# A change to a kernel

A Trainium2 kernel in raw Bass. Each change is traced through the code before it is run; then its result is given, and at the end why.

## The inputs

The reference program's inputs, by name, type and shape:

~~~text
x: float32 [4, 512, 512]
ctx_512: float32 [4, 512, 128]
L0_xattn_W0: float32 [8, 128, 64]
L0_xattn_a_self0: float32 [8, 64]
L0_xattn_a_neigh0: float32 [8, 64]
L0_xattn_b0: float32 [8, 64]
L0_xattn_W1: float32 [8, 512, 64]
L0_xattn_a_self1: float32 [8, 64]
L0_xattn_a_neigh1: float32 [8, 64]
L0_xattn_b1: float32 [8, 64]
L0_ffn_gate_w: float32 [16, 512]
L0_ffn_expert_up_w: float32 [16, 704, 512]
L0_ffn_expert_down_w: float32 [16, 512, 352]
L0_ffn_shared_up_w: float32 [1408, 512]
L0_ffn_shared_down_w: float32 [512, 704]
~~~

## The kernel

This version passes the check below. Parts that the changes do not touch are left out, as marked.

~~~python
import concourse.bass as bass
from concourse import mybir
from contextlib import ExitStack
def gat_then_experts(nc, x, ctxT, W0, as0, an0, b0, W1, as1, an1, b1, gateT, experts, out):
    f32 = mybir.dt.float32
    ALU = mybir.AluOpType
    ACT = mybir.ActivationFunctionType
    AX = mybir.AxisListType
    i32 = mybir.dt.int32
    f32r = mybir.dt.float32r
    G, N, D = x.shape
    P = 128
    NC = N // P
    H, F_IN, O = W0.shape
    KC = D // P
    TT = G * NC
    R = H * NC
# ... lines 18 to 20 left out
    HP = H // 2
    FEAT = O + 1
# ... lines 23 to 25 left out
    UNITS = ((0, 0), (1, 0), (0, 1), (2, 0), (1, 1), (3, 0), (2, 1), (3, 1))
    NU = len(UNITS)
    TILES = NU * R
# ... lines 29 to 32 left out
    T = G * N
    E = gateT.shape[1]
# ... lines 35 to 38 left out
    DC = 3
    WL = experts.shape[2]
    I = (WL - DC * D) // (2 * KC)
    LASTD = I - (DC - 1) * P
    SS = SH * TT
    RS = T * TOPK // P + E - 1
    ALWAYS = T * TOPK // P
# ... lines 46 to 50 left out
    PADS = P
    UP = KC * 2 * I
    PIECES = ((0, UP // 2), (UP // 2, UP), (UP, WL))
    PARTS = len(PIECES)
    x_v = x.rearrange("g (c p) d -> p (g c) d", p=P)
    ctx = ExitStack()
    with ctx:
        def sb(name, shape, dt=f32):
            return ctx.enter_context(nc.sbuf_tensor(name, shape, dt))
        def pb(name, shape, dt=f32):
            return ctx.enter_context(nc.psum_tensor(name, shape, dt))
        def sem(name):
            return ctx.enter_context(nc.semaphore(name))
        x_sb = sb("x_sb", [P, TT, D])
        ctx_sb = sb("ctx_sb", [P, N])
        w0_sb = sb("w0_sb", [P, 1, H, O])
# ... lines 67 to 73 stand in the diff
            return attention[:, at[0] - cols:at[0]]
# ... lines 75 to 87 stand in the diff
        rstd = sb("rstd", [P, TT])
        FH = NC * H * FEAT
        def with_ones(ap):
            return ap.rearrange("p (c h o) -> p c h o", c=NC, h=H)
        mask_a = shared_space(NC * N).rearrange("p (c n) -> p c n", c=NC)
        feat_odd = with_ones(shared_space(FH))
        st_sb = sb("st_sb", [2 * H, N])
        scol = sb("scol", [P, 2, NC, H])
        minus_mean = sb("minus_mean", [P, TT])
        t_sb = sb("t_sb", [P, 2, N])
        ring = shared_space(RING * N).rearrange("p (s n) -> p s n", n=N)
        mx = sb("mx", [P, RING])
        rec = sb("rec", [P, 2, NC])
        eT = shared_space(RING_T * N).rearrange("p (s c q) -> p s c q", s=RING_T, c=NC)
        w1_products = w_stage[:, WL:WL + 2 * KC * H * O].rearrange("p (n k m) -> p n k m", n=2, k=KC)
        mask_c = w_stage[:, WL:WL + NC * N].rearrange("p (c n) -> p c n", c=NC)
        masks = (mask_a, mask_b, mask_c, mask_a)
        pos = sb("pos", [P, N])
        neg = sb("neg", [P, N])
        t_rows = nc.dram_tensor("t_rows", [2, H, N], f32, kind="Internal").ap()
        with nc.sbuf_tensor("tri", [P, P], f32) as tri:
            pass
        tri_r = sb("tri_r", [P, P], f32r)
        with nc.sbuf_tensor("ones", [P, P], f32) as ones:
            pass
# ... lines 113 to 118 left out
        gate_sb = sb("gate_sb", [P, KC, E])
        xg = sb("xg", [P, 2, D])
        with nc.sbuf_tensor("feat_even", [P, FH], f32) as feat_even:
            pass
# ... lines 123 to 125 left out
        xT_hi = sb("xT_hi", [P, 2, KC, P], f32r)
        xT_lo = sb("xT_lo", [P, 2, KC, P], f32r)
        feat_end = sb("feat_end", [P, FH - 4 * KC * P])
# ... lines 129 to 145 left out
        with nc.sbuf_tensor("sq", [P, E, E], f32) as sq:
            pass
# ... lines 148 to 160 left out
        ENTRY = H * O // 2
# ... lines 162 to 175 left out
        sidx = sb("sidx", [P, 2], i32)
        sg = sb("sg", [P, I])
        hid = sb("hid", [P, I])
        hidT_hi = sb("hidT_hi", [P, DC, P], f32r)
        hidT_lo = sb("hidT_lo", [P, DC, P], f32r)
        up_sb = pos[:, 0:I]
# ... lines 182 to 188 stand in the diff
        def graph_rows(rows, g):
            return rows[g * N:(g + 1) * N, :].rearrange("(c p) d -> p c d", p=P)
        LATE_AT, SOFTMAX_AT, COUNTS_AT, ENTERS_AT = 3, 8, 14, 19
        GATHER_AT = (28, 28, 29, 30)
        tr_ps = pb("tr_ps", [P, 2, NC, P])
        o_ps = pb("o_ps", [P, 2, N])
        f_ps = pb("f_ps", [P, NC, H * O])
        z_ps = f_ps[:, 0:2, :]
        t_ps = f_ps[:, 2, :]
        prep_ps = f_ps[:, 3, :]
# ... lines 199 to 201 left out
        first_step, end_step = [0] * (NU + 1), [0] * (NU + 1)
        norm_step = {}
        for u in range(NU + 1):
            first_step[u] = end_step[u - 1] if u else 0
            if u - 1 in NORM_IN:
                norm_step[NORM_IN[u - 1]] = first_step[u]
                first_step[u] += NORM_STEPS
# ... lines 209 to 218 stand in the diff
            if n < SS and n % 2 == 0:
                return tr_ps[:, part, :, :].rearrange("p c q -> p (c q)")[:, 0:I]
            return o_ps[:, part, 0:I]
        def hidden_ps(a, b):
            return f_ps[:, 0, a * P:b * P].rearrange("p (c q) -> p c q", q=P)
        w0_in = sem("w0_in")
        a1_in = sem("a1_in")
# ... lines 226 to 231 stand in the diff
        t_out = sem("t_out")
        t_in = [sem(f"t_in{i}") for i in range(2)]
        setup_pool = sem("setup_pool")
        consts = sem("consts")
        ones_set = sem("ones_set")
        setup_dve = sem("setup_dve")
# ... lines 238 to 242 left out
        prep_done = sem("prep_done")
        prep_copied = sem("prep_copied")
# ... lines 245 to 268 left out
        pads_out = sem("pads_out")
# ... lines 270 to 284 left out
        raw_in = [sem(f"raw_in{p}") for p in range(PARTS)]
        hi_ready = sem("hi_ready")
        lo_ready = sem("lo_ready")
# ... lines 288 to 297 left out
        sp_waited, pool_waited, dve_waited, pe_waited = [sem(f"{n}_waited") for n in ("sp", "pool", "dve", "pe")]
        block = ctx.enter_context(nc.Block())
        @block.sync
        def _(sp):
            def load_graph(g):
                sp.dma_start(x_sb[:, NC * g:NC * (g + 1), :], x_v[:, NC * g:NC * (g + 1), :]).then_inc(x_in[g], 16)
            sp.dma_start(w0_sb[:, 0, :, :], W0.rearrange("h f o -> f h o")).then_inc(w0_in, 16)
            for n, a in enumerate((as0, an0)):
                sp.dma_start(att_bc[:, n, :], a.rearrange("h o -> (h o)").partition_broadcast(P)).then_inc(w0_in, 16)
            sp.dma_start(ctx_sb[:], ctxT[0, :, :]).then_inc(ctx_in, 16)
            load_graph(0)
            for n, a in enumerate((as1, an1)):
                sp.dma_start(att_bc[:, 2 + n, :], a.rearrange("h o -> (h o)").partition_broadcast(P)).then_inc(a1_in, 16)
            def load_shared(u):
                for p, (a, b) in enumerate(PIECES):
                    if u:
                        sp.wait_ge(raw_in[p], 16 * u)
                    sp.dma_start(w_stage[:, u * WL + a:u * WL + b], experts[E + u, :, a:b]).then_inc(raw_in[p], 16)
            def load_context(g):
                sp.wait_ge(prep_done, end_step[unit_of[g - 1, 0]])
                sp.dma_start(ctx_sb[:], ctxT[g, :, :]).then_inc(ctx_in, 16)
            def rows_out(u):
                sp.wait_ge(prep_copied, first_step[u] + (1 if UNITS[u][1] == 0 else KC + 1))
                sp.dma_start(t_rows[u % 2], st_sb[H:2 * H, :]).then_inc(t_out, 16)
                sp.wait_ge(t_out, 16 * u + 16)
            def row_in(u, h):
                q = H * u + h
                if q >= 2:
                    sp.wait_ge(z_ready, NC * (q - 1))
                sp.dma_start(t_sb[:, q % 2, :], t_rows[u % 2, h, :].partition_broadcast(P)).then_inc(t_in[q % 2], 16)
            def store_sum(g):
                sp.wait_ge(x2_ready, HP * (g + 1))
                sp.dma_start(graph_rows(out, g), x_sb[:, NC * g:NC * (g + 1), :]).then_inc(x2_out[g], 16)
            def store_normal(g):
                sp.wait_ge(xn_ready, NC * (g + 1))
                sp.dma_start(graph_rows(xn_rows, g), x_sb[:, NC * g:NC * (g + 1), :]).then_inc(xn_out[g], 16)
            sp.wait_ge(wa_ready, 1)
            for n, a in enumerate((b0, b1)):
                sp.dma_start(att_bc[:, n, :], a.rearrange("h o -> (h o)").partition_broadcast(P)).then_inc(b_in, 16)
# ... lines 337 to 339 left out
            for k in range(KC):
                sp.dma_start(w1_sb[:, k, :, :], W1[:, k * P:(k + 1) * P, :].rearrange("h f o -> f h o")).then_inc(w1_in, 16)
            load_context(1)
            load_graph(1)
            for u in range(NU):
                for h in range(2 if u == 0 else 0, H):
                    row_in(u, h)
                    if u == 0 and h in (2, 3):
# ... lines 348 to 356 stand in the diff
                        store_sum(UNITS[u - 1][0])
                    if h == 6 and u + 1 < NU:
                        rows_out(u + 1)
                    if h == 7 and u >= 1 and UNITS[u - 1] in ((0, 1), (1, 1)):
                        store_normal(UNITS[u - 1][0])
                    if u == 2 and h == 5:
# ... lines 363 to 370 stand in the diff
                for p, (a, b) in enumerate(PIECES):
                    sp.wait_ge(raw_in[p], 16 * n)
                    sp.sem_inc(sp_waited, 1)
                    sp.wait_ge(lo_ready, PARTS * (n - 2) + p + 1)
                    sp.dma_start(w_stage[:, i * WL + a:i * WL + b],
                                 experts[bass.ds(e, 1), :, a:b].rearrange("a p w -> p (a w)")).then_inc(raw_in[p], 16)
            load_expert(0, 0, SH)
            store_normal(3)
            load_expert(1, 1, SH + 1)
            with sp.Fori(1, E // 2) as j:
# ... lines 381 to 383 left out
        def _(pool):
# ... lines 385 to 388 left out
            for ap in feats:
                nc.gpsimd.memset(ap[:, :, :, O:FEAT], 1.0).then_inc(ones_set, 1)
            nc.gpsimd.memset(ones[:], 1.0).then_inc(moe_set, 1)
            nc.gpsimd.memset(below[:], 1.0).then_inc(moe_set, 1)
            nc.gpsimd.memset(zrow[:], 0.0).then_inc(moe_consts, 1)
# ... lines 394 to 402 left out
            nc.gpsimd.iota(pad_row[:], pattern=[[1, 1]], base=T, channel_multiplier=1, **exact).then_inc(moe_consts, 1)
# ... lines 404 to 406 left out
                nc.gpsimd.tensor_scalar(ring[:, r % RING, :], ring[:, r % RING, :], -1.0, mx[:, r % RING:r % RING + 1],
                                        ALU.mult, ALU.add).then_inc(shifted, 1)
            def w1_product(i):
                if i == 0:
                    pool.wait_ge(a1_in, 32)
                    pool.wait_ge(w1_in, 16 * KC)
# ... lines 413 to 418 stand in the diff
                    return
                j = p % HP
                pool.wait_ge(elu_done, p + 1)
                xt = x_sb[:, NC * g:NC * (g + 1), j * P:(j + 1) * P]
                nc.gpsimd.tensor_tensor(xt, xt, values[p % 2], ALU.add).then_inc(x2_ready, 1)
            def add_bias(u, c):
                n = end_step[u] - NC + c
                pool.wait_ge(prep_copied, n + 1)
                if u == 0 and c == 0:
                    pool.wait_ge(b_in, 32)
                biased = feats[u % 2][:, c, :, 0:O]
                nc.gpsimd.tensor_tensor(biased, biased, att_bc[:, UNITS[u][1], :].rearrange("p (h o) -> p h o", h=H), ALU.add).then_inc(bias_added, 1)
# ... lines 431 to 437 left out
            def make_mask(g, i):
                if i == 0 and g == 1:
                    pool.wait_ge(inverse_ready, 1)
                if i == 0 and g == 2:
                    pool.wait_ge(wa1_ready, 2)
                if i == 0 and g == 3:
                    pool.wait_ge(e_ready, R * (unit_of[0, 1] + 1))
# ... lines 445 to 448 left out
            def first_split_low(n):
                p, a, b = SPLIT_COLS[n]
                pool.wait_ge(first_high, n + 1)
                low = nc.gpsimd.tensor_tensor(split[:, WL + a:WL + b], w_stage[:, a:b], split[:, a:b].bitcast(f32), ALU.subtract)
                if b == PIECES[p][1]:
                    low.then_inc(lo_ready, 1)
            def shared_x_low(t, i):
                pool.wait_ge(xT_ready, t + 1)
                nc.gpsimd.tensor_tensor(xT_lo[:, i, :, :], tile_T(t), xT_hi[:, i, :, :].bitcast(f32), ALU.subtract).then_inc(xT_split, 1)
            for c in range(NC):
                add_bias(0, c)
            for r in range(TILES + TAIL):
                if r < TILES:
                    from_max(r)
                u, at = (r - BIAS_LAG) // R + 1, (r - BIAS_LAG) % R
                if 1 <= u < NU and at in FEATURES_AT[UNITS[u][1]]:
                    add_bias(u, FEATURES_AT[UNITS[u][1]].index(at))
                for g, a in ((1, 25), (2, R + 8), (3, 3 * R + 8)):
                    if 0 <= r - a < NC + 2:
# ... lines 468 to 473 stand in the diff
                if r % 2 == 0 and 0 <= n < len(SPLIT_COLS):
                    first_split_low(n)
                if r in (TILES - 2, TILES - 1):
                    shared_x_low(r - TILES + 2, r - TILES + 2)
            def shared_gate(s):
                pool.wait_ge(silu_done, s + 1)
# ... lines 480 to 482 left out
            def shared_hidden_low(s):
                pool.wait_ge(hidT_ready, s + 1)
                nc.gpsimd.tensor_tensor(hidT_lo[:, 0:DC - 1, :], hidT[:, 0:DC - 1, :], hidT_hi[:, 0:DC - 1, :].bitcast(f32), ALU.subtract)
                nc.gpsimd.tensor_tensor(hidT_lo[0:LASTD, DC - 1, :], hidT[0:LASTD, DC - 1, :],
                                        hidT_hi[0:LASTD, DC - 1, :].bitcast(f32), ALU.subtract).then_inc(hidT_split, 1)
# ... lines 488 to 505 left out
            def gather(r, b, copies, turns):
# ... lines 507 to 510 left out
                nc.gpsimd.indirect_dma_start(slot_x[b], None, xn_rows, bass.IndirectOffsetOnAxis(ap=gidx[:, b:b + 1], axis=0),
                                             bounds_check=T + PADS - 1, oob_is_err=True).then_inc(xg_in[b], 16)
            def scatter(r, i, copies, first=False):
# ... lines 514 to 516 left out
                pool.wait_ge(idx_copied, copies)
                pool.wait_ge(y_ready, r + 2)
                pool.sem_inc(pool_waited, 1)
                nc.gpsimd.indirect_dma_start(out, bass.IndirectOffsetOnAxis(ap=sidx[:, i:i + 1], axis=0), y_sb[:, i, :], None,
                                             bounds_check=T + PADS - 1, oob_is_err=True, compute_op=ALU.add).then_inc(added, 16)
            for s in range(SS):
                shared_step(s)
# ... lines 524 to 530 stand in the diff
                        gather(b, b, b + 1, -1)
            shared_hidden_low(SS - 1)
            gather(GATHERS, 0, GATHERS + 1, 1)
            add_rows(TT - 2, 0)
            add_rows(TT - 1, 1)
            for i in range(2):
                pool.wait_ge(tile_out[i], 16 * (TT // 2))
# ... lines 538 to 560 left out
        def _(act):
# ... lines 562 to 564 left out
            def slope_row(q):
# ... lines 566 to 568 left out
                nc.scalar.activation(t_ps, t_sb[:, q % 2, :], ACT.Copy, scale=SLOPE).then_inc(slope_ready, 1)
# ... lines 570 to 574 left out
            def copy_terms(u):
                n = first_step[u] + (0 if UNITS[u][1] == 0 else KC)
                act.wait_ge(prep_done, n + 1)
                if u >= 1:
                    act.wait_ge(t_out, 16 * u)
                nc.scalar.activation(st_sb[:], prep_ps[0:2 * H, :], ACT.Copy).then_inc(prep_copied, 1)
            def copy_columns(u):
                n = first_step[u] + (1 if UNITS[u][1] == 0 else KC + 1)
                act.wait_ge(prep_done, n + 1)
                if u >= 2:
                    act.wait_ge(z_ready, R * (u - 1))
                turned_terms = prep_ps[:, 0:NC * 2 * H].rearrange("p (c h) -> p c h", c=NC)
                nc.scalar.activation(scol[:, u % 2, :, :], turned_terms[:, :, 0:H], ACT.Copy, scale=SLOPE - 1.0).then_inc(prep_copied, 1)
# ... lines 588 to 594 stand in the diff
                if u >= 2:
                    act.wait_ge(mixed, R * (u - 1))
                nc.scalar.activation(feats[u % 2][:, c, :, 0:O], prep_ps.rearrange("p (h o) -> p h o", h=H), ACT.Copy).then_inc(prep_copied, 1)
            def copy_normal(g, at):
                n = norm_step[g]
                if at in NORM_TURN_AT:
                    c = NORM_TURN_AT.index(at)
                    act.wait_ge(prep_done, n + c + 1)
                    act.wait_ge(xn_out[g], 16)
                    nc.scalar.activation(tile_T(NC * g + c), prep_ps.rearrange("p (k q) -> p k q", k=KC), ACT.Copy).then_inc(prep_copied, 1)
                if at == NORM_LOGITS_AT[-1]:
                    act.wait_ge(prep_done, n + NORM_STEPS)
                    nc.scalar.activation(score[:, NC * g:NC * (g + 1), :], prep_ps[:, 0:NC * E].rearrange("p (c e) -> p c e", c=NC),
                                         ACT.Copy).then_inc(prep_copied, 1)
            def first_split(at):
                n = (at - SPLIT_HIGH_AT) // 2
# ... lines 611 to 613 left out
                if n == 0:
                    act.wait_ge(prep_done, end_step[NU - 1])
                act.wait_ge(raw_in[p], 16)
                nc.scalar.activation(split[:, a:b], w_stage[:, a:b], ACT.Copy).then_inc(first_high, 1)
            def second_split(p):
# ... lines 619 to 622 left out
                nc.scalar.activation(split[:, 2 * WL + a:2 * WL + b], w_stage[:, WL + a:WL + b], ACT.Copy).then_inc(hi_ready, 1)
            def shared_x(t, i):
                nc.scalar.activation(xT_hi[:, i, :, :], tile_T(t), ACT.Copy).then_inc(xT_ready, 1)
            def prepare(u, at):
                l = UNITS[u][1]
                if l == 1 and at in TURNED_AT:
                    copy_turned_h(u, TURNED_AT.index(at))
                if at == TERMS_AT:
                    copy_terms(u)
                if at == TURN_AT:
                    copy_columns(u)
                if at in FEATURES_AT[l]:
                    copy_features(u, FEATURES_AT[l].index(at))
            def value_step(q):
                p, i = q // 2, q % 2
                act.wait_ge(rec_ready, q + 1)
                if p >= 2 and i == 0:
                    act.wait_ge(elu_done, p - 1)
                    if UNITS[(p - 2) // HP][1] == 1:
                        act.wait_ge(x2_ready, HP * UNITS[(p - 2) // HP][0] + (p - 2) % HP + 1)
                for c in range(NC):
                    last = nc.scalar.activation(values[p % 2][:, c, O * i:O * i + O], mix_ps(q)[:, c, 0:O], ACT.Copy, scale=rec[:, q % 2, c:c + 1])
# ... lines 645 to 657 left out
            slope_row(0)
            copy_features(0, 2)
            copy_features(0, 3)
            for r in range(TILES + TAIL):
                if r < TILES:
                    exp_step(r)
# ... lines 664 to 669 stand in the diff
                    copy_normal(NORM_IN[u - 1], at)
                if r % NC == 3 and (r + 5) // NC < TILES // NC:
                    slope_row((r + 5) // NC)
                if r % NC == 3 and 0 <= (r - 7) // NC < TILES // NC:
                    value_step((r - 7) // NC)
                if r % 8 == 4 and 0 <= (r - 12) // 8 < TILES // 8:
                    elu_exp_step((r - 12) // 8)
                if r >= R * (NU - 1):
                    first_split(r - R * (NU - 1))
                if r - R * (NU - 1) in SHARED_X_AT:
                    n = SHARED_X_AT.index(r - R * (NU - 1))
# ... lines 681 to 686 left out
            def split_high(i, p, unit):
                a, b = PIECES[p]
                act.wait_ge(raw_in[p], 16 * (unit + 1))
                nc.scalar.activation(split[:, bass.ds(i * 2 * WL + a, b - a)], w_stage[:, bass.ds(i * WL + a, b - a)], ACT.Copy).then_inc(hi_ready, 1)
# ... lines 691 to 693 left out
            def x_high(n, i):
                act.wait_ge(turned, n + 1 - TT + TURNS_FREE)
                nc.scalar.activation(xT_hi[:, i, :, :], tr_ps[:, i, :, :], ACT.Copy).then_inc(xT_ready, 1)
            def hidden_high(s):
                act.wait_ge(hid_turned, s + 1)
                nc.scalar.activation(hidT_hi[:, 0:DC - 1, :], hidden_ps(0, DC - 1), ACT.Copy)
                nc.scalar.activation(hidT_hi[0:LASTD, DC - 1, :], f_ps[0:LASTD, 0, (DC - 1) * P:DC * P], ACT.Copy).then_inc(hidT_ready, 1)
            def shared_silu(s):
# ... lines 702 to 705 left out
                nc.scalar.activation(up_sb, up_bank(s, 1), ACT.Copy).then_inc(silu_done, 1)
            def shared_hidden(s):
                act.wait_ge(hid_turned, s + 1)
                for out_, in_ in ((hidT, hidden_ps), (hidT_hi, hidden_ps)):
                    nc.scalar.activation(out_[:, 0:DC - 1, :], in_(0, DC - 1), ACT.Copy)
                    last = nc.scalar.activation(out_[0:LASTD, DC - 1, :], in_(DC - 1, DC)[0:LASTD].rearrange("p c q -> p (c q)"), ACT.Copy)
                last.then_inc(hidT_ready, 1)
            def shared_sum(t):
# ... lines 714 to 716 left out
                nc.scalar.activation(y_sb[:, t % 2, :], f_ps[:, 2, :], ACT.Copy).then_inc(sum_copied, 1)
            def copy_late(n):
                act.wait_ge(late_turned, n + 1)
                act.wait_ge(xn_out[LATE[1]], 16)
                nc.scalar.activation(tile_T(LATE[0] * NC + n), f_ps[:, 1, :].rearrange("p (k q) -> p k q", k=KC), ACT.Copy).then_inc(late_copied, 1)
# ... lines 722 to 775 left out
        def _(dve):
            made = [0]
            def then(ins):
                made[0] += 1
                ins.then_inc(setup_dve, 1)
                dve.wait_ge(setup_dve, made[0])
            dve.wait_ge(w0_in, 16 * 3)
            for n in range(2):
                then(nc.vector.tensor_tensor(prod[:], w0_sb[:, 0, :, :].rearrange("p h o -> p (h o)"), att_bc[:, n, :], ALU.mult))
                then(nc.vector.tensor_reduce(out=wa[:, 0, n * H:(n + 1) * H], in_=prod[:].rearrange("p (h o) -> p h o", h=H),
# ... lines 786 to 790 left out
            def deviation(a, b):
                for t in range(a, b):
                    last = nc.vector.bn_aggr(mv[:, t, :], stats[:, t, :])
                then(last)
# ... lines 795 to 799 left out
            def mask_normalize(g, c):
                t = NC * g + c
                nc.vector.tensor_scalar(masks[g][:, c, :], x_sb[:, t, :], mv[:, t, 0:1],
                                        rstd[:, t:t + 1], ALU.subtract, ALU.mult).then_inc(mask_step, 1)
# ... lines 804 to 811 left out
            def slope_step(r):
                u, h, c, q = r // R, r // NC % H, r % NC, r // NC
                if r % R == 0:
                    dve.wait_ge(prep_copied, first_step[u] + (2 if UNITS[u][1] == 0 else KC + 2))
# ... lines 816 to 821 left out
            def score_step(r):
                u, c, slot = r // R, r % NC, r % RING
                if r % R == 0:
                    dve.wait_ge(mask_step, 2 * NC * (UNITS[u][0] + 1))
# ... lines 826 to 828 left out
                nc.vector.tensor_tensor_reduce(
                    out=ring[:, slot, :], in0=z_ps[:, r % 2, :], in1=masks[UNITS[u][0]][:, c, :],
                    scale=1.0, scalar=3.0e38, op0=ALU.add, op1=ALU.min,
                    accum_out=mx[:, slot:slot + 1]).then_inc(e_ready, 1)
            def reciprocal_step(q):
# ... lines 834 to 836 left out
                nc.vector.reciprocal(rec[:, q % 2, :], mix_ps(q)[:, :, O]).then_inc(rec_ready, 1)
            def elu_step(p):
                u, j = p // HP, p % HP
                g, l = UNITS[u]
                dve.wait_ge(elu_exp, p + 1)
                if l == 0:
                    if g >= 1:
                        dve.wait_ge(prep_done, first_step[unit_of[g - 1, 1]] + j + 1)
                    out_ = h_sb[:, :, j * P:(j + 1) * P]
                else:
                    out_ = values[p % 2]
                nc.vector.scalar_tensor_tensor(out_, below_zero, -1.0, values[p % 2], ALU.add, ALU.max).then_inc(elu_done, 1)
            def sum_products(n):
                if n == 0:
# ... lines 851 to 856 stand in the diff
                last = nc.vector.bn_stats(stats[:, NC * g + c, :], x_sb[:, NC * g + c, :])
                if c == NC - 1:
                    then(last)
            def normal_deviation(g):
                a, b = NC * g, NC * (g + 1)
                for t in range(a, b):
                    last = nc.vector.bn_aggr(mv[:, t, :], stats[:, t, :])
                then(last)
                v, y, bits = newton[:, 0, a:b], rstd[:, a:b], newton[:, 1, a:b].bitcast(i32)
# ... lines 866 to 872 stand in the diff
                    then(nc.vector.scalar_tensor_tensor(y, w, 1.5, y, ALU.add, ALU.mult))
            def normalize(g, c):
                t = NC * g + c
                if c == 0:
                    dve.wait_ge(x2_out[g], 16)
                nc.vector.tensor_scalar(x_sb[:, t, :], x_sb[:, t, :], mv[:, t, 0:1], rstd[:, t:t + 1],
                                        ALU.subtract, ALU.mult).then_inc(xn_ready, 1)
# ... lines 880 to 889 left out
            then(last)
            deviation(0, NC)
            then(inverse_deviation(0, NC, 1))
            for i in range(NC + 2):
                make_mask(0, i)
            for r in range(TILES + TAIL):
# ... lines 896 to 901 left out
                    reciprocal_step((r - 8) // NC)
                if r % 8 == 2 and 0 <= (r - 18) // 8 < TILES // 8 - 1:
                    elu_step((r - 18) // 8)
                if 8 <= r < 8 + TT - NC:
                    last = statistics(r - 4)
                if r == 20:
                    then(last)
# ... lines 909 to 914 stand in the diff
                    normal_step(g, r - R * (unit_of[g, 1] + 1) - NORM_FROM)
                if r == TILES - 1:
                    for c in range(NC):
                        normal_statistics(2, c)
                    normal_deviation(2)
                    for c in range(NC):
                        normalize(2, c)
            steps = [0]
            def step(ins):
                steps[0] += 1
                ins.then_inc(route_step, 1)
                return steps[0]
            def after(n):
                dve.wait_ge(route_step, n)
            def wide(ap, n):
                return ap.unsqueeze(len(ap.shape)).to_broadcast(list(ap.shape) + [n])
            def second_low(p):
                a, b = PIECES[p]
                dve.wait_ge(hi_ready, p + 1)
                nc.vector.tensor_tensor(split[:, 3 * WL + a:3 * WL + b], w_stage[:, WL + a:WL + b],
                                        split[:, 2 * WL + a:2 * WL + b].bitcast(f32), ALU.subtract).then_inc(lo_ready, 1)
            second_low(0)
            for n in range(NC):
                if n == 2:
                    elu_step(TILES // 8 - 1)
                dve.wait_ge(late_turned, n + 1)
                if n == 0:
                    dve.wait_ge(xn_out[LATE[0]], 16)
                nc.vector.tensor_copy(tile_T(LATE[0] * NC + n), f_ps[:, n % 2, :].rearrange("p (k q) -> p k q", k=KC)).then_inc(late_copied, 1)
# ... lines 944 to 952 left out
            dve.wait_ge(prep_copied, first_step[NU])
# ... lines 954 to 956 left out
            nc.vector.tensor_tensor(score[:], logits, wide(rmax[:], E), ALU.subtract).then_inc(shift_done, 1)
# ... lines 958 to 1014 left out
            after(step(nc.vector.tensor_tensor(tok_k[:], wide(token[:], TOPK), row_f[:], ALU.subtract)))
            after(step(nc.vector.tensor_scalar(tok_k[:], tok_k[:], float(-T), None, ALU.add)))
            after(step(nc.vector.tensor_copy(w_hi[:], w_k[:])))
            after(step(nc.vector.tensor_tensor(w_lo[:], w_k[:], w_hi[:].bitcast(f32), ALU.subtract)))
# ... lines 1019 to 1067 left out
            def split_low(i, p, count_before):
                a, b = PIECES[p]
                dve.wait_ge(hi_ready, count_before - PARTS + p + 1)
                nc.vector.tensor_tensor(split[:, bass.ds((i * 2 + 1) * WL + a, b - a)], w_stage[:, bass.ds(i * WL + a, b - a)],
                                        split[:, bass.ds(i * 2 * WL + a, b - a)].bitcast(f32), ALU.subtract).then_inc(lo_ready, 1)
# ... lines 1073 to 1075 left out
            def x_low(r, i):
                dve.wait_ge(xT_ready, TT + r + 1)
                nc.vector.tensor_tensor(xT_lo[:, i, :, :], tr_ps[:, i, :, :], xT_hi[:, i, :, :].bitcast(f32), ALU.subtract).then_inc(xT_split, 1)
            def hidden_low(r):
                dve.wait_ge(hidT_ready, SS + r + 1)
                nc.vector.tensor_tensor(hidT_lo[:, 0:DC - 1, :], hidden_ps(0, DC - 1), hidT_hi[:, 0:DC - 1, :].bitcast(f32), ALU.subtract)
                nc.vector.tensor_tensor(hidT_lo[0:LASTD, DC - 1, :], f_ps[0:LASTD, 0, (DC - 1) * P:DC * P],
                                        hidT_hi[0:LASTD, DC - 1, :].bitcast(f32), ALU.subtract).then_inc(hidT_split, 1)
# ... lines 1084 to 1094 left out
            def slot(r, i, first=False):
# ... lines 1096 to 1101 left out
                with dve.If(new):
# ... lines 1103 to 1105 left out
                    pieces = PARTS * (SH + new)
# ... lines 1107 to 1116 left out
            split_low(0, 0, PARTS * SH)
            split_low(0, 1, PARTS * SH)
            x_low(0, 0)
            split_low(0, 2, PARTS * SH)
# ... lines 1121 to 1132 left out
        def _(pe):
# ... lines 1134 to 1142 left out
            def mix_step(r):
                u, h, c = r // R, r // NC % H, r % NC
                q = r // NC
                if r % R == 0:
# ... lines 1147 to 1156 left out
            def rows(w, k):
                return w[:, k, :, :].rearrange("p h o -> p (h o)")
            def bank_free(n):
                if n >= 1:
                    pe.wait_ge(prep_copied, n)
            def turn_h(u, k):
                n = first_step[u] + k
                pe.wait_ge(elu_done, HP * unit_of[UNITS[u][0], 0] + k + 1)
                bank_free(n)
                for c in range(NC):
                    last = nc.tensor.transpose(prep_ps[:, c * P:(c + 1) * P], h_sb[:, c, k * P:(k + 1) * P], ident[:])
                last.then_inc(prep_done, 1)
            def terms(u, k):
                g, l = UNITS[u]
                n = first_step[u] + (0 if l == 0 else KC)
                if k == 0:
# ... lines 1173 to 1185 stand in the diff
                n = first_step[u] + (1 if UNITS[u][1] == 0 else KC + 1)
                pe.wait_ge(prep_copied, n)
                for c in range(NC):
                    last = nc.tensor.transpose(prep_ps[:, c * 2 * H:(c + 1) * 2 * H], st_sb[:, c * P:(c + 1) * P], ident[0:2 * H, 0:2 * H])
                last.then_inc(prep_done, 1)
            def features(u, c, k):
                l = UNITS[u][1]
                n = end_step[u] - NC + c
                if k == 0:
                    bank_free(n)
                bank = prep_ps
# ... lines 1197 to 1203 stand in the diff
                for k in range(KC):
                    last = nc.tensor.matmul(f_ps[:, bank, n * E:(n + 1) * E], tile_T(t)[:, k, :], gate_sb[:, k, :],
                                            start=(k == 0), stop=(k == KC - 1))
                return last
            def normal(g, at):
                n = norm_step[g]
                if at in NORM_TURN_AT:
                    c = NORM_TURN_AT.index(at)
# ... lines 1212 to 1214 left out
                    for k in range(KC):
                        last = nc.tensor.transpose(prep_ps[:, k * P:(k + 1) * P], x_sb[:, t, k * P:(k + 1) * P], ident[:])
                    last.then_inc(prep_done, 1)
                if at in NORM_LOGITS_AT:
                    pair = NORM_LOGITS_AT.index(at)
# ... lines 1220 to 1224 left out
                    if pair == 1:
                        last.then_inc(prep_done, 1)
            def prepare(u, at):
                l = UNITS[u][1]
                if l == 0:
                    if at == TERMS_AT:
                        terms(u, 0)
                    if at in FEATURES_AT[0]:
                        features(u, FEATURES_AT[0].index(at), 0)
                else:
                    if at in TURNED_AT:
                        turn_h(u, TURNED_AT.index(at))
                    if at in (TERMS_AT - 1, TERMS_AT):
                        for k in range(2):
                            terms(u, 2 * (at - TERMS_AT + 1) + k)
                    if TURN_AT < at <= TURN_AT + NC * KC:
                        features(u, (at - TURN_AT - 1) // KC, (at - TURN_AT - 1) % KC)
                if at == TURN_AT:
# ... lines 1243 to 1249 left out
            for r in range(TILES):
                if r + AHEAD_T < TILES:
                    transpose_step(r + AHEAD_T)
                if r // R in NORM_IN:
                    normal(NORM_IN[r // R], r % R)
                if r // R + 1 < NU:
                    prepare(r // R + 1, r % R)
                mix_step(r)
            def late_turn(n):
                t = LATE[0] * NC + n
                pe.wait_ge(xn_ready, t + 1)
                bank = n % 2 if n < NC else 1
                if n >= 2:
                    pe.wait_ge(late_copied, n - 1 if n < NC else n)
                for k in range(KC):
                    last = nc.tensor.transpose(f_ps[:, bank, k * P:(k + 1) * P], x_sb[:, t, k * P:(k + 1) * P], ident[:])
                last.then_inc(late_turned, 1)
            def late_logit(n):
                pe.wait_ge(late_copied, n + 1)
                if n == 0:
                    pe.wait_ge(prep_copied, first_step[NU])
# ... lines 1271 to 1280 left out
            def enter(t, i, first=False, last=False):
                pe.wait_ge(entry_ready, t + 1)
                for k in range(TOPK):
                    done = nc.tensor.matmul(f_ps[:, 1, 0:ENTRY], row_hot[:, i, k, :], entry[:, i, k, :],
                                            start=(first and k == 0), stop=(last and k == TOPK - 1))
                done.then_inc(entered, 1)
            def turn(n, i, arrived, count, b=None):
                pe.wait_ge(arrived, count)
                rows_in = slot_x[i if b is None else b]
                for k in range(KC):
                    last = nc.tensor.transpose(tr_ps[:, i, k, :], rows_in[:, k * P:(k + 1) * P], ident[:])
                last.then_inc(turned, 1)
            def up(n, i, s, half):
# ... lines 1294 to 1296 left out
                for part in range(2):
                    for k in range(KC):
                        at = half * 2 * WL + (2 * k + part) * I
                        hi, lo = split[:, bass.ds(at, I)], split[:, bass.ds(at + WL, I)]
                        bank = up_bank(s if isinstance(s, int) else SS, part)
                        nc.tensor.matmul(bank, xT_hi[:, i, k, :], hi, start=(k == 0), stop=False)
                        nc.tensor.matmul(bank, xT_hi[:, i, k, :], lo, start=False, stop=False)
                        last = nc.tensor.matmul(bank, xT_lo[:, i, k, :], hi, start=False, stop=(k == KC - 1))
                last.then_inc(up_done, 1)
            def down(s, half, free, first=True, final=True, load=lambda: None):
# ... lines 1307 to 1309 left out
                for c in range(DC):
                    rows = P if c < DC - 1 else LASTD
                    at = half * 2 * WL + UP + c * D
                    if c == DC - 1:
                        loaded = load()
                    hi, lo = split[0:rows, bass.ds(at, D)], split[0:rows, bass.ds(at + WL, D)]
                    nc.tensor.matmul(f_ps[:, 2, :], hidT_hi[0:rows, c, :], hi, start=(first and c == 0), stop=False)
                    nc.tensor.matmul(f_ps[:, 2, :], hidT_hi[0:rows, c, :], lo, start=False, stop=False)
                    last = nc.tensor.matmul(f_ps[:, 2, :], hidT_lo[0:rows, c, :], hi, start=False, stop=(final and c == DC - 1))
                last.then_inc(down_done, 1)
                return loaded
            def turn_hidden(s):
                pe.wait_ge(hid_ready, s + 1)
                for c in range(DC):
                    rows = P if c < DC - 1 else LASTD
                    last = nc.tensor.transpose(f_ps[0:rows, 0, c * P:(c + 1) * P], hid[:, c * P:c * P + rows], ident[:])
# ... lines 1326 to 1344 left out
            pe.wait_ge(lo_ready, PARTS)
# ... lines 1346 to 1352 left out
            pe.wait_ge(lo_ready, PARTS * SH)
# ... lines 1354 to 1364 left out
            def routed_up(r, i, expert):
                pe.wait_ge(lo_ready, PARTS * (SH + expert) + PARTS - 1)
                up(TT + r, i, SS + r, expert % 2)
            def routed_down(r, expert, load=lambda: None):
                pe.wait_ge(lo_ready, PARTS * (SH + expert) + PARTS)
# ... lines 1370 to 1400 left out
def kernel(**inputs):
# ... lines 1402 to 1406 left out
    P, D, I, E = 128, 512, 352, 16
    def up_rows(w):
        return w.T.reshape(D // P, P, 2 * I).transpose(1, 0, 2).reshape(P, -1)
    def down_rows(w):
        full = np.zeros((3 * P, D), w.dtype)
        full[:I] = w.T
        return full.reshape(3, P, D).transpose(1, 0, 2).reshape(P, -1)
    units = [(a["expert_up_w"][e], a["expert_down_w"][e]) for e in range(E)]
    S = 2 * I
    for u in range(2):
        rows = slice(u * I, (u + 1) * I)
        units.append((np.concatenate([a["shared_up_w"][0:S][rows], a["shared_up_w"][S:2 * S][rows]]),
                      a["shared_down_w"][:, rows]))
    experts = np.stack([np.concatenate([up_rows(u), down_rows(d)], axis=1) for u, d in units])
    arrays = dict(zip(_IN, (a["x"], a["ctx_512"].transpose(0, 2, 1), a["W0"], a["a_self0"], a["a_neigh0"], a["b0"],
                            a["W1"], a["a_self1"], a["a_neigh1"], a["b1"], a["gate_w"].T, experts)))
# ... lines 1423 to 1425 left out
    T = a["x"].shape[0] * a["x"].shape[1]
    out = nc.dram_tensor("out_rows", (T + P, D), mybir.dt.float32, kind="ExternalOutput").ap()
    gat_then_experts(nc, *args, out)
    r = run_bass_kernel_spmd(nc, [{f"in_{n}": v for n, v in arrays.items()}], core_ids=[0])
    return r.results[0]["out_rows"][:T].reshape(a["x"].shape)
~~~

## The check

Each version is built for the chip and then run in the instruction-level simulator with its race detector on. The run must end, and the outputs must be finite and agree with the reference within bounds. A version can fail by a data race, a semaphore race, a deadlock, NaN or inf, wrong values, a read of memory that it has not written, or a refusal by the build. The simulator fills memory that was never written with NaN and refuses most reads of bytes that still belong to an earlier tile.

## Change 1, to the kernel above

~~~diff
--- before.py
+++ after.py
@@ -67,7 +67,9 @@
         with nc.sbuf_tensor("attention", [P, 4 * WL], f32) as attention:
             pass
         split = ctx.enter_context(nc.sbuf_tensor("split", [P, 4 * WL], f32r))
-        w_stage = sb("w_stage", [P, 2 * WL])
+        with nc.sbuf_tensor("w_stage", [P, 2 * WL], f32) as w_stage:
+            pass
+        w1_split = sb("w1_split", [P, 2 * WL], f32r)
         at = [0]
         def shared_space(cols):
             at[0] += cols
@@ -75,13 +77,18 @@
         w1_sb = shared_space(KC * H * O).rearrange("p (k h o) -> p k h o", k=KC, h=H)
         mask_b = shared_space(NC * N).rearrange("p (c n) -> p c n", c=NC)
         h_sb = shared_space(NC * H * O).rearrange("p (c m) -> p c m", c=NC)
-        hT = shared_space(KC * N).rearrange("p (c n) -> p c n", c=KC)
+        at[0] += KC * N
+        hT_hi = split[:, at[0] - KC * N:at[0]].rearrange("p (c n) -> p c n", c=KC)
+        hT_lo = split[:, 0:KC * N].rearrange("p (c n) -> p c n", c=KC)
+        w1_hi, w1_lo = [w1_split[:, a:a + KC * H * O].rearrange("p (k m) -> p k m", k=KC) for a in (0, KC * H * O)]
         at[0] = 2 * WL
         with nc.sbuf_tensor("att_bc", [P, 4, H * O], f32) as att_bc:
             pass
         entry = sb("entry", [P, 2, TOPK, H * O // 2], f32r)
         prod = sb("prod", [P, H * O])
         wa = sb("wa", [P, 1 + KC, 2 * H])
+        wa_hi = sb("wa_hi", [P, KC, 2 * H], f32r)
+        wa_lo = sb("wa_lo", [P, KC, 2 * H], f32r)
         ident = sb("ident", [P, P])
         stats = sb("stats", [P, TT, 6])
         mv = sb("mv", [P, TT, 2])
@@ -182,7 +189,7 @@
         hidT = neg[:, 0:DC * P].rearrange("p (c q) -> p c q", q=P)
         y_sb = t_sb
         slot_x = [xg[:, 0, :], xg[:, 1, :], x_sb[:, 0, :], x_sb[:, 1, :]]
-        zrow = sb("zrow", [PADS, D // 2])
+        zrow = sb("zrow", [PADS, D // 4])
         xn_rows = nc.dram_tensor("xn_rows", [T + PADS, D], f32, kind="Internal").ap()
         def tile_T(t):
             return x_sb[:, t, :].rearrange("p (k q) -> p k q", k=KC)
@@ -209,10 +216,10 @@
             end_step[u] = first_step[u] + (STEPS[UNITS[u][1]] if u < NU else 0)
         unit_of = {gl: u for u, gl in enumerate(UNITS)}
         NORM_TURN_AT, NORM_LOGITS_AT = (1, 3, 5, 7), (9, 10)
-        SPLIT_HIGH_AT, SPLIT_LOW_AT = 4, 12
-        SHARED_X_AT = (22, 24)
+        SPLIT_HIGH_AT, SPLIT_LOW_AT = 8, 16
+        SHARED_X_AT = (23, 25)
         SPLIT_COLS = [(p, c, min(c + N, b)) for p, (a, b) in enumerate(PIECES) for c in range(a, b, N)]
-        TERMS_AT, TURN_AT, TURNED_AT = 12, 13, (3, 5, 7, 9)
+        TERMS_AT, TURN_AT, TURNED_AT, TURNED_LOW = 12, 13, (1, 3, 5, 7), 6
         FEATURES_AT = ((16, 19, 22, 25), (17, 21, 25, 29))
         EVAC_LAG, BIAS_LAG = 2, 5
         def up_bank(n, part):
@@ -226,6 +233,10 @@
         b_in = sem("b_in")
         w1_in = sem("w1_in")
         products_ready = sem("products_ready")
+        w1_high = sem("w1_high")
+        w1_low = sem("w1_low")
+        turned_high = sem("turned_high")
+        wa1_split = sem("wa1_split")
         wa1_ready = sem("wa1_ready")
         x_in = [sem(f"x_in{g}") for g in range(G)]
         ctx_in = sem("ctx_in")
@@ -348,9 +359,10 @@
                         load_graph(h)
                     if h == 1 and u in (1, 3):
                         load_context((u + 1) // 2 + 1)
-                    if u == 1 and h == 3:
+                    if u == NU - 1 and h == 2:
+                        sp.wait_ge(prep_done, end_step[NU - 1])
                         load_shared(0)
-                    if u == NU - 1 and h == 3:
+                    if u == NU - 1 and h == 4:
                         sp.wait_ge(e_ready, R * (unit_of[2, 1] + 1))
                         load_shared(1)
                     if h == 5 and UNITS[u - 1] in ((0, 1), (1, 1), (2, 1)):
@@ -363,8 +375,8 @@
                         sp.dma_start(gate_sb[:], gateT.rearrange("(k p) e -> p k e", p=P)).then_inc(gate_in, 16)
                         sp.wait_ge(moe_consts, MC)
                         for rows in (xn_rows, out):
-                            for a in (0, D // 2):
-                                sp.dma_start(rows[T:T + PADS, a:a + D // 2], zrow[:]).then_inc(pads_out, 16)
+                            for a in range(0, D, D // 4):
+                                sp.dma_start(rows[T:T + PADS, a:a + D // 4], zrow[:]).then_inc(pads_out, 16)
             store_normal(2)
             store_sum(3)
             def load_expert(e, i, n):
@@ -413,6 +425,11 @@
                 k, n = i // 2, i % 2
                 nc.gpsimd.tensor_tensor(w1_products[:, n, k, :], w1_sb[:, k, :, :].rearrange("p h o -> p (h o)"), att_bc[:, 2 + n, :],
                                         ALU.mult).then_inc(products_ready, 1)
+            W1_LOW_AT = (17, 19, 21, 23)
+            def w1_low_part(k):
+                pool.wait_ge(w1_high, k + 1)
+                nc.gpsimd.tensor_tensor(w1_lo[:, k, :], w1_sb[:, k, :, :].rearrange("p h o -> p (h o)"), w1_hi[:, k, :].bitcast(f32),
+                                        ALU.subtract).then_inc(w1_low, 1)
             def add_residual(p):
                 g, l = UNITS[p // HP]
                 if l == 0:
@@ -468,6 +485,8 @@
                         make_mask(g, r - a)
                 if 8 <= r < 8 + 2 * KC:
                     w1_product(r - 8)
+                if r in W1_LOW_AT:
+                    w1_low_part(W1_LOW_AT.index(r))
                 if r % 8 == 3 and 0 <= (r - 19) // 8 < TILES // 8:
                     add_residual((r - 19) // 8)
                 n = (r - R * (NU - 1) - SPLIT_LOW_AT) // 2
@@ -524,7 +543,7 @@
                 if s == GATHER_AT[0]:
                     for g in range(G):
                         pool.wait_ge(xn_out[g], 16)
-                    pool.wait_ge(pads_out, 64)
+                    pool.wait_ge(pads_out, 128)
                     pool.wait_ge(tables_ready, 1)
                 for b in range(GATHERS):
                     if s == GATHER_AT[b]:
@@ -588,7 +607,10 @@
             def copy_turned_h(u, k):
                 n = first_step[u] + k
                 act.wait_ge(prep_done, n + 1)
-                nc.scalar.activation(hT[:, k, :], prep_ps, ACT.Copy).then_inc(prep_copied, 1)
+                nc.scalar.activation(hT_hi[:, k, :], prep_ps, ACT.Copy).then_inc(turned_high, 1)
+            def w1_high_part(k):
+                act.wait_ge(w1_in, 16 * KC)
+                nc.scalar.activation(w1_hi[:, k, :], w1_sb[:, k, :, :].rearrange("p h o -> p (h o)"), ACT.Copy).then_inc(w1_high, 1)
             def copy_features(u, c):
                 n = end_step[u] - NC + c
                 act.wait_ge(prep_done, n + 1)
@@ -664,6 +686,8 @@
                 if r == 0:
                     slope_row(1)
                 u, at = (r - EVAC_LAG) // R + 1, (r - EVAC_LAG) % R
+                if r in (10, 12, 14, 16):
+                    w1_high_part((r - 10) // 2)
                 if 1 <= u < NU:
                     prepare(u, at)
                 if u - 1 in NORM_IN:
@@ -851,6 +875,13 @@
                     dve.wait_ge(products_ready, 2 * KC)
                 nc.vector.tensor_reduce(out=wa[:, 1:1 + KC, n * H:(n + 1) * H], in_=w1_products[:, n, :, :].rearrange("p k (h o) -> p k h o", h=H),
                                         op=ALU.add, axis=AX.X, negate=True).then_inc(wa1_ready, 1)
+            def turned_low(u, k):
+                i = [v for v in range(u) if UNITS[v][1] == 1]
+                dve.wait_ge(turned_high, KC * len(i) + k + 1)
+                if u == unit_of[0, 1] and k == 0:
+                    dve.wait_ge(products_ready, 2 * KC)
+                    dve.wait_ge(w1_low, KC)
+                nc.vector.tensor_tensor(hT_lo[:, k, :], prep_ps, hT_hi[:, k, :].bitcast(f32), ALU.subtract).then_inc(prep_copied, 1)
             def normal_statistics(g, c):
                 if c == 0:
                     dve.wait_ge(x2_ready, HP * (g + 1))
@@ -866,7 +897,7 @@
                 then(nc.vector.tensor_scalar(v, mv[:, a:b, 1], EPS, None, ALU.add))
                 then(nc.vector.tensor_scalar(bits, v.bitcast(i32), 1, None, ALU.logical_shift_right))
                 then(nc.vector.tensor_scalar(y.bitcast(i32), bits, -1.0, float(0x5f3759df), ALU.mult, ALU.add))
-                for _ in range(4):
+                for _ in range(3):
                     w = newton[:, 1, a:b]
                     then(nc.vector.scalar_tensor_tensor(w, y, -0.5, y, ALU.mult, ALU.mult))
                     then(nc.vector.tensor_tensor(w, w, v, ALU.mult))
@@ -909,6 +940,13 @@
                     deviation(NC, TT)
                 if r in (21, 23):
                     sum_products((r - 21) // 2)
+                if r == 25:
+                    dve.wait_ge(wa1_ready, 2)
+                    then(nc.vector.tensor_copy(wa_hi[:], wa[:, 1:1 + KC, :]))
+                    nc.vector.tensor_tensor(wa_lo[:], wa[:, 1:1 + KC, :], wa_hi[:].bitcast(f32), ALU.subtract).then_inc(wa1_split, 1)
+                u, at = r // R + 1, r % R - TURNED_LOW
+                if u < NU and UNITS[u][1] == 1 and at in TURNED_AT:
+                    turned_low(u, TURNED_AT.index(at))
                 if r == 24:
                     inverse_deviation(NC, TT, 2).then_inc(inverse_ready, 1)
                 for g in EARLY:
@@ -1173,13 +1211,15 @@
                     if l == 0:
                         pe.wait_ge(ctx_in, 16 * g + 16)
                     else:
-                        pe.wait_ge(wa1_ready, 2)
+                        pe.wait_ge(wa1_split, 1)
                     bank_free(n)
                 bank = prep_ps[0:2 * H, :]
                 if l == 0:
                     nc.tensor.matmul(bank, wa[:, 0, :], ctx_sb[:], start=True, stop=True).then_inc(prep_done, 1)
                 else:
-                    done = nc.tensor.matmul(bank, wa[:, 1 + k, :], hT[:, k, :], start=(k == 0), stop=(k == KC - 1))
+                    nc.tensor.matmul(bank, wa_hi[:, k, :], hT_hi[:, k, :], start=(k == 0), stop=False)
+                    nc.tensor.matmul(bank, wa_lo[:, k, :], hT_hi[:, k, :], start=False, stop=False)
+                    done = nc.tensor.matmul(bank, wa_hi[:, k, :], hT_lo[:, k, :], start=False, stop=(k == KC - 1))
                     if k == KC - 1:
                         done.then_inc(prep_done, 1)
             def turn_terms(u):
@@ -1197,7 +1237,12 @@
                 if l == 0:
                     nc.tensor.matmul(bank, ctx_sb[:, c * P:(c + 1) * P], rows(w0_sb, 0), start=True, stop=True).then_inc(prep_done, 1)
                 else:
-                    done = nc.tensor.matmul(bank, hT[:, k, c * P:(c + 1) * P], rows(w1_sb, k), start=(k == 0), stop=(k == KC - 1))
+                    if c == 0 and k == 0:
+                        pe.wait_ge(w1_low, KC)
+                    high, low = hT_hi[:, k, c * P:(c + 1) * P], hT_lo[:, k, c * P:(c + 1) * P]
+                    nc.tensor.matmul(bank, high, w1_hi[:, k, :], start=(k == 0), stop=False)
+                    nc.tensor.matmul(bank, high, w1_lo[:, k, :], start=False, stop=False)
+                    done = nc.tensor.matmul(bank, low, w1_hi[:, k, :], start=False, stop=(k == KC - 1))
                     if k == KC - 1:
                         done.then_inc(prep_done, 1)
             def logits(t, bank, n):
~~~

### Trace

1. Hunks in order.
- `w_stage` is scoped and released, and `w1_split` (f32r, `2*WL`) is taken after it.
- `hT` becomes `hT_hi` and `hT_lo` in `split`. `w1_hi` and `w1_lo` lie in `w1_split`.
- `wa_hi` and `wa_lo` are new. `zrow` is halved.
- `SPLIT_HIGH_AT`, `SPLIT_LOW_AT`, `SHARED_X_AT` and `TURNED_AT` move. `TURNED_LOW` is new.
- Semaphores `w1_high`, `w1_low`, `turned_high` and `wa1_split` are new.
- SP issues `load_shared(0)` at u=7, h=2 behind a wait, and `load_shared(1)` at h=4.
- Pad stores become eight, and the `pads_out` wait becomes 128.
- Pool adds `w1_low_part`. ACT adds `w1_high_part`, and `copy_turned_h` increments another semaphore.
- DVE adds `turned_low` and the `wa` split. Newton runs 3 rounds.
- PE terms and features become triple f32r products.

2. Layout. D=512, KC=4, H*O=512, N=512, I=352, so WL = 2816+1536 = 4352. In `attention`, `w1_sb` is 0..2048, `mask_b` 2048..4096, `h_sb` 4096..6144, and the old hT 6144..8192. `hT_hi` keeps 6144..8192. `hT_lo` is 0..2048, exactly `w1_sb`. `w1_hi`/`w1_lo` fill 0..4096 of the staging bytes, below WL, so `w1_products` and `mask_c` (from column 4352) are untouched.

3. Space. `wa_hi` and `wa_lo` add 2*4*16*4 = 512 bytes per partition. `zrow` drops from 256 to 128 columns, which gives back 512 bytes. The sum is level, with equal sizes for the aliases.

4. Does `hT_lo` destroy `w1_sb` too early? Its readers are `w1_product` (Pool r=8..15), `w1_high_part` (ACT r=10..16) and `w1_low_part` (Pool r=17..23). The first `turned_low` waits `products_ready` 8 and `w1_low` 4. `w1_low` implies `w1_high`. Features no longer read `w1_sb`. These two waits cover every reader.

5. Is `w1_split` overwritten by the shared expert while in use? `load_shared(0)` now follows `prep_done >= end_step[NU-1]`, the last feature product of unit 7. PE reaches it at r = 192+29 = 221. SP has by then issued row q=58, tiles 232..235, so the wait cannot starve PE. ACT's first split at r=232 waits `raw_in`, and needs nothing from SP past that load. `load_shared(1)` keeps its `e_ready` 224 wait.

6. Chain of turns for unit 2, (0,1). PE `turn_h(2,k)` is at r=33, 35, 37, 39. ACT's copy is at r=35, 37, 39, 41, and DVE's low part at r=39, 41, 43, 45. `turn_h(2,3)` at PE r=39 waits `elu_done` 4 (DVE r=42) and `prep_copied` from `turned_low(2,2)` (DVE r=43). Can DVE reach 43 while PE has mixed only 0..38? Its reciprocal at r=40 is q=8, needing tiles through 35. The next, r=44, needs 36..39 and comes later. ACT's `elu_exp_step(3)` is at r=36. ACT's copy for k=2 is at r=39, ahead of its `value_step(8)`. Terms at PE r=43 wait DVE r=45, whose latest reciprocal q=9 needs mixed 40; PE has 43. The ring depth and transpose lead are in left-out lines; nothing printed closes a cycle.

7. `prep_copied` now has two incrementers. Each copy waits the `prep_done` of its own step, and each PE step first waits the previous copy. `turned_low` waits `turned_high` with KC*len(i)+k+1: unit 2 gives 1..4, unit 4 gives 5..8, unit 7 gives 13..16. So the increments are in one chain. ACT's read of `prep_ps` completes before DVE's read of that bank, so no PSUM collision of the kind the Trainium skill's PSUM page describes.

8. `hT_hi` reuse: the next unit's turn needs the last feature copy of the preceding unit, which follows PE's reads. `first_split` overwrites columns 0..4352 only after `prep_done end_step[NU-1]`, and the low half follows `first_high`.

9. Operands. Every new matmul has f32r on both sides, 512 output columns, one bank, and start only on the first of twelve. DVE subtracts one PSUM input and one SBUF input. `wa_hi` is followed by `then`, so `wa_lo` reads finished data, and PE waits `wa1_split`. The same-engine read-after-write hazard on the VectorE page is met by that wait.

10. Newton: a first error near 3.4e-2 goes to about 2e-3, 5e-6, then below fp32 rounding. Three rounds suffice. Pads: two tensors times four stores times 16 = 128, matching the wait, and columns 0..512 are covered.

11. Moved splits. `SPLIT_COLS` has 3+3+3 = 9 entries. ACT runs them at r=232..248, and Pool at r=240..256. The tail must reach r=267 for `add_residual(31)`, so r=256 exists. `shared_x` at r=247, 249 precedes Pool's 254, 255.

12. `lo_ready` has increments from Pool (3) and then DVE `second_low`. Formerly Pool's ninth part at r=252 preceded `from_max(255)`, which orders it before DVE's last reciprocal. Now it is at r=256, after `from_max(255)`. Could DVE's `second_low(0)` supply the third count for `pe.wait_ge(lo_ready, PARTS)`? It waits `hi_ready` 1 from `second_split(0)`, whose own waits (lines 619 to 622) are left out, so the order is not shown. In time, Pool has one `shared_x_low` and one 512-column subtract left. DVE's increment needs the last exponent, transposes, mixes, a 1408-column ACT copy and a 1408-column subtract. Values would come out right, yet an ordering gap is possible. SP's `load_expert` is safe, since `store_sum(3)` needs the last residual, Pool r=267.

13. Weighing. The riskiest new access is `hT_lo` over `w1_sb`, closed by `dve.wait_ge(w1_low, KC)`. The one open place is the third `lo_ready` count, a possible semaphore race resting on unseen lines. No certain fault was met, and the forecast is a pass with that reservation.

Verdict before the run: it passes the check (chance of passing: 66 in 100).

### Result

The version failed with a semaphore race.

~~~text
SemaphoreRace: DVE (I-6277) increments semaphore 182:lo_ready from 3 to 4 and is not ordered after PE (I-11104)'s wait for it >= 3, which can be met by Pool (I-1072) (incremented it to 3) and also by this update: on hardware the wait may pass after either.
~~~

## Trying a fix

Step 12 found it. Pool (I-1072) makes `lo_ready` 3; DVE (I-6277), the increment of `second_low(0)`, raises it from 3 to 4; PE (I-11104) is `pe.wait_ge(lo_ready, PARTS)`. A repair can put Pool's third increment before DVE's first, which a wait on DVE does directly.

~~~diff
--- before.py
+++ after.py
@@ -972,4 +972,5 @@
                 nc.vector.tensor_tensor(split[:, 3 * WL + a:3 * WL + b], w_stage[:, WL + a:WL + b],
                                         split[:, 2 * WL + a:2 * WL + b].bitcast(f32), ALU.subtract).then_inc(lo_ready, 1)
+            dve.wait_ge(lo_ready, PARTS)
             second_low(0)
             for n in range(NC):
~~~

DVE's increment to 4 now follows the three that PE's wait counts, so it cannot stand in for one of them; the same edge covers SP's waits for 1 to 3. The risk is a deadlock. Pool's ninth part at r=256 follows `add_residual(29)`, which needs `elu_done` 30, inside DVE's finished loop; `elu_step(31)` is needed only at r=267. ACT's splits end at r=248. Left-out lines or a hidden second fault remain a modest doubt. Chance of passing: 87 in 100.

The patched version passed the check.

The run confirms that the added wait removes the race and closes no cycle, in the simulator; the patched version was not run on a chip. It cures the fault, since DVE's increment now follows the three that PE's wait counts. It gives up any overlap of `second_low(0)` with Pool's remaining low parts. Untested alternative: `SPLIT_LOW_AT` of 14, which puts Pool's ninth part at r=254, ahead of `from_max(255)`.

## Why change 1 failed

The rule, from the message and the repair: an increment that could itself satisfy a wait must be ordered after that wait, or after the increments that the wait is meant to count.

Before the change no printed wait on `lo_ready` gave that order on DVE. It came indirectly, from Pool's ninth part standing ahead of `from_max(255)`; some waits of the chain from there to DVE's last reciprocal are in left-out lines.

On hardware PE's wait could pass before Pool's write of the low half for columns 3840 to 4352. Whether PE could then read stale `split` values is not shown. Those columns are read in `down`, which also reads `hidT_lo`, and for the shared expert Pool writes `hidT_lo` in `shared_hidden_low`, later in its stream than the ninth part. The waits at the head of `down` are left out. The message reports the semaphore's order, not a data race.

The trace in hindsight. Step 12 found the place, then set it aside with "In time, Pool has one `shared_x_low` and one 512-column subtract left" and "Values would come out right". An estimate of duration is not an order, and the check named semaphore races separately from wrong values.

Step 13 repeated the error by weighing the gap as a reservation and forecasting a pass. The printed lines already showed two producers on one counter, the loss of the order traced for r=252, and a `second_low` whose one printed wait was on ACT's `hi_ready`. The patched version adds the missing wait just ahead of that call.

The recount of these other points holds: the nine parts, ACT at 232 to 248, Pool at 240 to 256, the level space sum, and 128 for `pads_out`. Step 12 was also right that SP's load is covered by `store_sum(3)`.

To carry over. When a change delays one engine's increments on a semaphore that a second engine also increments, look, for each wait on it, for what still puts the second engine's increments after the ones that the wait counts, or after the wait itself. If the old order ran through a later instruction that the moved one has now passed, that path is lost and another must be found, however much slower the second engine looks.
